# A change to a kernel

A Trainium2 kernel in raw Bass. Each change is traced through the code before it is run; then its result is given, and at the end why.

## The inputs

From the reference program:

~~~python
kernel_name = 'mk_adaln_d2_jaxref_r8_42ce68'
~~~

The reference program's inputs, by name, type and shape:

~~~text
L0_attn_x: float32 [2, 1024, 128]
L0_attn_W_rvk: float32 [384, 128]
L0_attn_W_out: float32 [128, 128]
L0_attn_time_decay: float32 [128]
L0_attn_time_first: float32 [128]
L0_ffn_Wr: float32 [128, 8]
L0_ffn_br: float32 [8]
L0_ffn_W1: float32 [8, 128, 512]
L0_ffn_b1: float32 [8, 512]
L0_ffn_W2: float32 [8, 512, 128]
L0_ffn_b2: float32 [8, 128]
L0_c: float32 [2, 128]
L0_wmod: float32 [128, 768]
L1_attn_time_maa_x: float32 [1, 1, 128]
L1_attn_time_maa_w: float32 [1, 1, 128]
L1_attn_time_maa_k: float32 [1, 1, 128]
L1_attn_time_maa_v: float32 [1, 1, 128]
L1_attn_time_maa_r: float32 [1, 1, 128]
L1_attn_time_maa_g: float32 [1, 1, 128]
L1_attn_maa_w1: float32 [128, 160]
L1_attn_maa_w2: float32 [5, 32, 128]
L1_attn_time_decay: float32 [1, 1, 128]
L1_attn_td_w1: float32 [128, 64]
L1_attn_td_w2: float32 [64, 128]
L1_attn_u: float32 [16, 8]
L1_attn_Wr: float32 [128, 128]
L1_attn_Wk: float32 [128, 128]
L1_attn_Wv: float32 [128, 128]
L1_attn_Wg: float32 [128, 128]
L1_attn_Wo: float32 [128, 128]
L1_attn_ln_g: float32 [128]
L1_attn_ln_b: float32 [128]
L1_ffn_W1: float32 [8, 512, 128]
L1_ffn_W2: float32 [8, 128, 512]
L1_ffn_Wr: float32 [8, 128]
L1_c: float32 [2, 128]
L1_wmod: float32 [128, 768]
~~~

## The kernel

This version passes the check below. Parts that the changes do not touch are left out, as marked.

~~~python
from contextlib import ExitStack
import numpy as np
import concourse.bass as bass
# ... lines 4 to 9 stand in the diff
P = 128
NB = 2
T = 1024
N = NB * T
BLK = 512
NBLK = N // BLK
BPB = T // BLK
# ... lines 17 to 27 left out
HK = 8
EMIX = 32
EDEC = 64
LN_EPS = 1e-5
# ... lines 32 to 37 stand in the diff
C_COND = 12
NCOL = 16
MIXES = ("w", "k", "v", "r", "g")
KVR_PAIR = ((0, 1, 3), (2, 0, 1))
TABLE = ("gelu_and_others", "silu_and_others")
STEP_ACC = 6
T_OUT0, T_LN1, T_ROUTE1 = 15, 18, 34
T_LN2, T_PROJ, PROJ_STEP = 9, 24, 3
T_GN, T_LN3, T_ROUTE3 = 2, 18, 34
def run(parts):
    for _ in parts:
        pass
def between(parts):
    due = [next(parts)]
    def after(step):
        while due[0] is not None and due[0] <= step:
# ... lines 54 to 59 stand in the diff
    run(other)
def program(nc, x_d, wrvk_d, wout0_d, cols_d, wmod_d, wp_d, b1_d, b2_d, br_d, wr_d,
            maaw1_d, maaw2_d, tdw1_d, tdw2_d, wproj_d, const_d, out_d, gate_d):
    with ExitStack() as ctx:
        def sb(name, shape, dt=F32):
            return ctx.enter_context(nc.sbuf_tensor(name, shape, dt))
        def sem(name):
            return ctx.enter_context(nc.semaphore(name))
# ... lines 68 to 74 left out
        g_hi = sb("g_hi", [P, RING, BLK], F32R)
        g_lo = sb("g_lo", [P, RING, BLK], F32R)
        sel = sb("sel", [P, HK, P], F32R)
        cols = sb("cols", [P, NCOL])
# ... lines 79 to 85 stand in the diff
        cond = sb("cond", [P, 2 * NB])
        one_c = sb("one_c", [P, 2, 2, NB])
        gate = sb("gate", [P, 2, 2, NB])
# ... lines 89 to 100 left out
        wproj = sb("wproj", [P, 5, P])
        consts = sb("consts", [P, 19, P])
        ident = consts[:, 17, :]
# ... lines 104 to 111 stand in the diff
        arena = sb("arena", [P, 26 * T + 8])
        at = [0]
        def view(width):
            a = arena[:, at[0]:at[0] + width]
            at[0] += width
# ... lines 117 to 119 left out
        ln_end = at[0]
# ... lines 121 to 124 left out
        at[0] = ln_end
# ... lines 126 to 131 left out
        A1 = [{k: view(T) for k in ("K", "R", "V", "G", "dec")}]
# ... lines 133 to 135 left out
        at[0] = ln_end
# ... lines 137 to 145 left out
        at[0] = state_end - T
# ... lines 147 to 149 left out
        s_x = [sem(f"x_loaded{i}") for i in range(NBLK)]; s_cols = sem("cols_loaded"); s_den = sem("attn0_denominator"); s_rden = sem("attn0_denominator_inverse"); s_ln = sem("log_taken"); s_small = sem("small_loaded"); s_mod_in = sem("mod_loaded")
        s_a0w = sem("attn0_weights_loaded"); s_const = sem("consts_loaded"); s_a1w = sem("attn1_weights_loaded")
        s_set = sem("constants_set")
        s_modps = sem("mod_products"); s_silu = sem("cond_silu"); s_mod = sem("mod_ready"); s_chain = sem("dve_chain")
        s_mean = sem("ln_mean"); s_xc = sem("ln_centred"); s_sq = sem("ln_squared"); s_var = sem("ln_var")
        s_std = sem("ln_std"); s_dg = sem("ln_inverse_on_diagonal"); s_rs = sem("ln_inverse_spread"); s_ge = sem("gn_inverse_expanded"); s_gr = sem("gn_inverse_spread"); s_h = sem("ln_h"); s_hsp = sem("ln_h_split")
        s_xup = sem("x_updated")
        s_kvr = sem("attn0_products"); s_ev0 = sem("attn0_evacuated"); s_pp = sem("attn0_running_max")
        s_arg = sem("attn0_exp_args"); s_argp = sem("attn0_pool_args"); s_exp = sem("attn0_exps")
        s_e2v = sem("attn0_weighted_values"); s_wkv = sem("attn0_wkv"); s_out0 = sem("attn0_out")
        s_wraw = [sem("w_raw_loaded0"), sem("w_raw_loaded1")]
        s_wsp = sem("w_split"); s_b1 = sem("bias1_placed")
        s_logit = sem("logits"); s_lev = sem("logits_shifted"); s_lexp = sem("logits_exp"); s_gate = sem("gates_ready")
        s_gT = sem("gates_turned"); s_gTs = sem("gates_turned_copied"); s_gdram = sem("gates_in_dram")
        s_g8 = sem("gates_rows_loaded"); s_gbc = [sem("gates_broadcast0"), sem("gates_broadcast1")]
        s_p1 = sem("first_products"); s_act = sem("hidden_activated"); s_lo = sem("hidden_low_part")
        s_p2 = sem("second_products"); s_ev = sem("expert_block_read"); s_bias2 = sem("bias2_products")
        s_mx = sem("attn1_proj_products"); s_mxa = sem("attn1_act_read"); s_mxd = sem("attn1_dve_read")
        s_xmx = sem("attn1_mixed_input"); s_xf = sem("attn1_mix_ready")
        s_ruk = sem("attn1_ruk"); s_dec = sem("attn1_decay"); s_acc = sem("expert_sum"); s_vsp = sem("attn1_v_split"); s_q = sem("attn1_q"); s_y0 = sem("attn1_y0")
# ... lines 170 to 176 stand in the diff
            b, o = i // BPB, (i % BPB) * BLK
            return H[:, b, 1 + o:1 + o + BLK]
        def ln_bank(l, b, i):
            return PP[:, (4 if (l, b) == (0, 1) else 6) + i, :]
        def side(i):
            return PP[:, 6 + i, :]
# ... lines 183 to 185 left out
        JOBS = [("mixA", "act"), ("mixB", "act"), ("Mw", "dve"), ("Mk", "dve"), ("td1", "act"), ("Mv", "dve"),
                ("k", "act"), ("td2", "act"), ("Mr", "dve"), ("v", "act"), ("Mg", "dve"), ("r", "act"), ("g", "act")]
        NACT = sum(r == "act" for _, r in JOBS)
        NDVE = len(JOBS) - NACT
        def read_count(b, idx, i):
            who = JOBS[idx][1]
            before = sum(r == who for _, r in JOBS[:idx])
            jobs = NACT if who == "act" else NDVE
            return (s_mxa if who == "act" else s_mxd), BPB * (jobs * b + before) + i + 1
        def job(name):
            return [n for n, _ in JOBS].index(name)
        ACC_HALF = BPB * (1 + NE)
        @block.sync
        def _(sp):
            sp.dma_start(cols[:], cols_d).then_inc(s_cols, 16)
# ... lines 201 to 221 left out
            def load_g(h, e, p):
# ... lines 223 to 225 left out
                src = gate_d[h, bass.ds(e, 1), :] if not isinstance(e, int) else gate_d[h, e:e + 1, :]
                sp.dma_start(gbc[:, p, :], src.rearrange("o n -> (o n)").partition_broadcast(P)).then_inc(s_gbc[p], 16)
            for h in range(HALVES):
# ... lines 229 to 231 left out
                if h == NB:
                    sp.wait_ge(s_yps, NB * HK)
# ... lines 234 to 247 left out
            for i in range(NBLK):
                sp.wait_ge(s_xup, 3 * NBLK + i + 1)
                sp.dma_start(blk(out_d, i), blk(x, i)).then_inc(s_done, 16)
            sp.wait_ge(s_done, 16 * NBLK)
        @block.gpsimd
        def _(pool):
# ... lines 254 to 266 stand in the diff
                    pool.wait_ge(s_p2, STEPS * (m - 1))
                pool.tensor_tensor(w_hi[:, p, :], w_raw[:, p, :], zero[:, 0:1].broadcast_to([P, 2 * FH]), ALU.add).then_inc(s_wsp, 1)
                pool.wait_ge(s_wsp, 2 * m + 1)
# ... lines 270 to 277 left out
            def attn0_values(b):
# ... lines 279 to 281 left out
                pool.tensor_tensor(A["K"], A["dE2"], A["V"], ALU.mult).then_inc(s_e2v, 1)
                pool.wait_ge(s_exp, 4 * b + 4)
                pool.tensor_tensor(A["p"], A["d2"], A["V"], ALU.mult).then_inc(s_e2v, 1)
# ... lines 285 to 290 left out
            for h in range(HALVES):
# ... lines 292 to 297 left out
                if h == NB - 1:
                    for n in range(NB * HK):
# ... lines 300 to 304 left out
                        pool.tensor_tensor(prod[n % 2], A1[n // HK]["R"], S[n % 2][:, 0:T], ALU.mult).then_inc(s_prod, 1)
        @block.scalar
        def _(act):
            act.dma_start(H[:, :, 1:1 + 6 * P], wmod_d).then_inc(s_mod_in, 16)
# ... lines 309 to 329 stand in the diff
                        act.wait_ge(s_kvr, 3 * b + n + 1)
                        act.activation(A0[b][name], pair(KVR_PAIR[b][n]), func).then_inc(s_ev0, 1)
                act.preload_act_table_set("natural_log_exp_and_others")
                for b in range(NB):
                    A = A0[b]
                    for name, (count, value) in (("dE1", (s_arg, 3 * b + 1)), ("dE2", (s_argp, 2 * b + 1)),
                                                 ("d2", (s_arg, 3 * b + 3)), ("d1", (s_argp, 2 * b + 2))):
                        act.wait_ge(count, value)
                        act.activation(A[name], A[name], ACT.Exp).then_inc(s_exp, 1)
                d, first = A0[0]["dE1"], A0[0]["dE2"]
                act.wait_ge(s_den, 1)
                act.activation(first, d, ACT.Ln).then_inc(s_ln, 1)
# ... lines 342 to 348 stand in the diff
                act.preload_act_table_set(TABLE[h // NB])
            def experts(h, beside=None):
                F = h // NB
                def step(n, s, e):
# ... lines 353 to 357 left out
                    if F == 0:
                        p = (s // STEPS) % 2
                        if s % STEPS == 0:
                            act.activation(b1e[:, p, :], b1[:, bass.ds(e * NC, NC)], ACT.Copy).then_inc(s_b1, 1)
                        act.wait_ge(s_b1, NE * h + e + 1)
                        kw = dict(bias=b1e[:, p, s % NC:s % NC + 1])
                    func = ACT.Gelu if F == 0 else ACT.Silu
# ... lines 365 to 371 left out
                if h == NB:
                    act.wait_ge(s_yps, NB * HK)
                if beside:
                    for i in range(BODIES):
                        body(i)
# ... lines 377 to 391 stand in the diff
                        if name == "mixA":
                            act.activation(blk(mixA[b], i), src, ACT.Tanh).then_inc(s_mxa, 1)
                        elif name == "mixB":
                            act.activation(blk(mixB[b], i)[0:EMIX], src[0:EMIX], ACT.Tanh).then_inc(s_mxa, 1)
# ... lines 396 to 447 stand in the diff
        @block.tensor
        def _(pe):
            pe.wait_ge(s_silu, 1)
# ... lines 451 to 457 left out
            def layer_norm(l, b, t=0):
                k0 = NBLK * l + BPB * b
                yield t
                for i in range(BPB):
                    if l == 0:
                        pe.wait_ge(s_x[BPB * b + i], 16)
                        pe.wait_ge(s_set, 2)
# ... lines 465 to 471 stand in the diff
                        last = pe.matmul(ln_bank(l, b, i)[:, n:n + 1], blk(sq[b], i)[:, n * P:(n + 1) * P],
                                         jmean[:, 0:1], start=True, stop=True)
                    last.then_inc(s_var, 1)
                yield t + 8
                for i in range(BPB):
                    pe.wait_ge(s_dg, k0 + i + 1)
                    pe.matmul(ln_bank(l, b, i), ones[:], blk(sq[b], i), start=True, stop=True).then_inc(s_rs, 1)
# ... lines 479 to 490 left out
            def attn0_out(b, t=0):
# ... lines 492 to 497 left out
                for i in range(BPB):
                    pe.matmul(side(i), wout0[:], blk(A0[b]["p"], i), start=True, stop=True).then_inc(s_out0, 1)
            def route(h, t=0):
                F, b = h // NB, h % NB
                yield t
                pe.wait_ge(s_h, NBLK * (2 * F + 1) + BPB * (b + 1))
                pe.wait_ge(s_small, 16 * 4)
                for n in range(NT):
                    last = pe.matmul(PP[:, 6, n * NE:(n + 1) * NE], H[:, b, 1 + n * P:1 + (n + 1) * P], wr[:, F, :],
                                     start=True, stop=True)
                last.then_inc(s_logit, 1)
                yield t + 11
                pe.wait_ge(s_gate, h + 1)
                pe.wait_ge(s_const, 16)
                pe.transpose(PP[0:NT * NE, 7, 0:P], sm3[:, 5, :, :].rearrange("p t e -> p (t e)"), ident).then_inc(s_gT, 1)
            def stage1(h, i, s):
# ... lines 514 to 522 left out
                if c == 0:
                    pe.wait_ge(s_hsp, 2 * (NBLK * F + k + 1))
# ... lines 525 to 545 left out
            def experts(h, beside=None, joined=False):
                def body(i, last=False):
                    for s in range(BODY):
# ... lines 549 to 551 left out
                        if h < NB and isinstance(i, int) and i == 0 and s == STEP_ACC:
                            pe.wait_ge(s_g8, 16 * (h + 1))
                            for k in range(BPB):
                                pe.matmul(side(k), b2[:], blk(g8, k)[0:NE], start=True, stop=True).then_inc(s_bias2, 1)
# ... lines 556 to 564 left out
            def attn1_proj(b, t=0):
                for idx, (name, reader) in enumerate(JOBS):
                    yield t + PROJ_STEP * idx
                    for i in range(BPB):
                        if idx:
                            pe.wait_ge(*read_count(b, idx - 1, i))
                        rows = P
                        if name in ("mixA", "mixB"):
                            pe.wait_ge(s_xmx, BPB * b + i + 1)
                            lhs, rows = (maaw1[:, 0:P], P) if name == "mixA" else (maaw1[:, P:5 * EMIX], EMIX)
                            src = y0[b]
                        elif name[0] == "M":
                            f = MIXES.index(name[1])
                            if f < 4:
                                pe.wait_ge(*read_count(b, 0, i))
                                lhs, src = maaw2[f * EMIX:(f + 1) * EMIX, :], mixA[b][f * EMIX:(f + 1) * EMIX]
                            else:
                                pe.wait_ge(*read_count(b, 1, i))
                                lhs, src = maaw2g[:], mixB[b][0:EMIX]
                        elif name == "td1":
                            pe.wait_ge(s_xf, BPB * 5 * b + i + 1)
                            lhs, src, rows = tdw1[:], xf[b][0], EDEC
                        elif name == "td2":
                            pe.wait_ge(*read_count(b, job("td1"), i))
                            lhs, src = tdw2[:], td1[b][0:EDEC]
                        else:
                            f = MIXES.index(name)
                            pe.wait_ge(s_xf, BPB * (5 * b + f) + i + 1)
                            lhs, src = wproj[:, {"k": 0, "v": 1, "r": 2, "g": 3}[name], :], xf[b][f % 2]
                        pe.matmul(side(i)[0:rows], lhs, blk(src, i), start=True, stop=True).then_inc(s_mx, 1)
            def attn1_state(b):
                def bonus():
                    pe.wait_ge(s_ruk, b + 1)
                    pe.wait_ge(s_mxa, BPB * NACT * (b + 1))
                    for i in range(BPB):
                        last = pe.matmul(PP[:, 4 + i, :], headones, blk(yy[b], i), start=True, stop=True)
                    last.then_inc(s_q, 1)
                def spread(j):
                    n = b * HK + j
                    pe.wait_ge(s_vsp, 2 * (b + 1))
                    if n >= 2:
                        pe.wait_ge(s_kv, n - 1)
                    for i in range(BPB):
                        at0 = PP[:, 2 * (n % 2) + i, :]
                        pe.matmul(at0, sel[:, j, :], blk(h_lo, BPB * b + i), start=True, stop=False)
                        last = pe.matmul(at0, sel[:, j, :], blk(h_hi, BPB * b + i), start=False, stop=True)
                    last.then_inc(s_vb, 1)
                def gather(j):
                    n = b * HK + j
                    pe.wait_ge(s_prod, n + 1)
                    if j == 0:
                        pe.wait_ge(s_y0, b + 1)
                    for i in range(BPB):
                        last = pe.matmul(PP[:, 4 + i, :], consts[:, HK + j, :], blk(prod[n % 2], i),
                                         start=(j == 0), stop=(j == HK - 1), skip_group_check=True)
                    last.then_inc(s_yps, 1)
                if b:
                    pe.wait_ge(s_y, b)
                spread(0)
                bonus()
                spread(1)
                for j in range(HK):
                    yield
                    if j + 2 < HK:
                        spread(j + 2)
                    gather(j)
            def group_norm(b, t=0):
                heads = P // HK
                yield t
# ... lines 634 to 647 stand in the diff
                        last = pe.matmul(side(i)[:, n * P:(n + 1) * P], blk(yy[b], i)[:, n * P:(n + 1) * P], ident,
                                         start=True, stop=True)
                    last.then_inc(s_gr, 1)
                yield t + 12
                for i in range(BPB):
                    pe.wait_ge(s_yn, BPB * b + i + 1)
                    pe.matmul(side(i), wproj[:, 4, :], blk(y0[b], i), start=True, stop=True).then_inc(s_out1, 1)
            run(layer_norm(0, 0))
            run(layer_norm(0, 1))
            attn0()
            run(attn0_out(0))
            run(layer_norm(1, 0))
            run(route(0))
            for s in range(LOOK):
                stage1(0, 0, s)
            def rest0():
                yield from attn0_out(1, T_OUT0)
                yield from layer_norm(1, 1, T_LN1)
                yield from route(1, T_ROUTE1)
            experts(0, between(rest0()), joined=True)
# ... lines 668 to 683 stand in the diff
            def rest1():
                yield from group_norm(1, T_GN)
                yield from layer_norm(3, 1, T_LN3)
                yield from route(3, T_ROUTE3)
# ... lines 688 to 690 left out
        def _(dve):
            chain = [0]
            def link(ins):
                chain[0] += 1
                ins.then_inc(s_chain, 1)
                dve.wait_ge(s_chain, chain[0])
            def col(c):
                return cols[:, c:c + 1]
            dve.wait_ge(s_modps, 1)
            link(dve.tensor_copy(mod[:].rearrange("p l j b -> p (l j b)"), PP[:, 0, 0:2 * 6 * NB]))
            for l in range(2):
                sc, ga = mod[:, l, 1:6:3, :], mod[:, l, 2:6:3, :]
                dve.tensor_scalar(one_c[:, l], sc, 1.0, None, ALU.add).then_inc(s_mod, 1)
                link(dve.tensor_scalar(gate_sgn[:, l], ga, 0.0, 2.0, ALU.is_ge, ALU.mult))
                link(dve.tensor_scalar(gate_sgn[:, l], gate_sgn[:, l], -1.0, None, ALU.add))
                link(dve.tensor_tensor(gate_abs[:, l], gate_sgn[:, l], ga, ALU.mult))
                dve.scalar_tensor_tensor(gate[:, l], gate_abs[:, l], GATE_FLOOR, gate_sgn[:, l], ALU.max, ALU.mult).then_inc(s_mod, 1)
            dve.wait_ge(s_silu, 2)
# ... lines 709 to 729 stand in the diff
                    k = BPB * b + i
                    dve.wait_ge(s_rs, k0 + i + 1)
                    link(dve.scalar_tensor_tensor(blk(xc[b], i), blk(xc[b], i), one_c[:, L, half, b:b + 1],
                                                  ln_bank(l, b, i), ALU.mult, ALU.mult))
                    dve.tensor_scalar(h_blk(k), blk(xc[b], i), mod[:, L, 3 * half, b:b + 1], None, ALU.add).then_inc(s_h, 1)
                    if half:
                        yield t + 11 + 2 * i
                        dve.wait_ge(s_h, k0 + i + 1)
                        dve.tensor_copy(blk(h_hi, k), h_blk(k)).then_inc(s_hsp, 1)
                        dve.wait_ge(s_hsp, 2 * (NBLK * L + k) + 1)
                        dve.tensor_tensor(blk(h_lo, k), h_blk(k), blk(h_hi, k).bitcast(F32), ALU.subtract).then_inc(s_hsp, 1)
            def attn0_exponents(b):
# ... lines 742 to 747 left out
                dve.tensor_tensor_scan(A["pp"][:, 1:T + 1], wdec[:, 0:1].broadcast_to([P, T]), A["K"], NEG_BIG,
                                       ALU.add, ALU.max).then_inc(s_pp, 1)
# ... lines 750 to 752 left out
                dve.scalar_tensor_tensor(A["p"], A["K"], col(C_U0), prev, ALU.add, ALU.max).then_inc(s_arg, 1)
                dve.wait_ge(s_arg, 3 * b + 2)
                dve.scalar_tensor_tensor(A["d2"], A["K"], col(C_U0), A["p"], ALU.add, ALU.subtract).then_inc(s_arg, 1)
            def attn0_denominator(b):
# ... lines 757 to 765 left out
                dve.tensor_tensor(A["dE1"], A["dE1"], A["d2"], ALU.add).then_inc(s_den, 1)
# ... lines 767 to 773 left out
            def attn0_quotient0():
# ... lines 775 to 779 left out
                dve.scalar_tensor_tensor(A["p"], A["d1"], -1.0, A["R"], ALU.mult, ALU.mult).then_inc(s_wkv, 1)
            def attn0_quotient1(t):
# ... lines 782 to 788 left out
                link(dve.tensor_tensor(A["d1"], A["d1"], A["dE1"], ALU.mult))
                yield t + 9
                dve.wait_ge(s_ev0, 6)
                dve.tensor_tensor(A["p"], A["d1"], A["R"], ALU.mult).then_inc(s_wkv, 1)
            def attn0_add(b, t=0):
                yield t
                for i in range(BPB):
                    k = BPB * b + i
                    dve.wait_ge(s_out0, k + 1)
                    dve.scalar_tensor_tensor(blk(x, k), side(i), gate[:, 0, 0, b:b + 1], blk(x, k),
                                             ALU.mult, ALU.add).then_inc(s_xup, 1)
            def over_experts(k):
                return small[:, k, :].unsqueeze(2).broadcast_to([P, NT, NE])
# ... lines 802 to 808 stand in the diff
                else:
                    link(dve.tensor_copy(sm3[:, 0], logits))
                link(dve.tensor_reduce(small[:, 0, :], sm3[:, 0], AX_X, ALU.max))
# ... lines 812 to 814 left out
                link(dve.tensor_reduce(small[:, 1, :], sm3[:, 1], AX_X, ALU.add))
                link(dve.reciprocal(small[:, 2, :], small[:, 1, :]))
                link(dve.tensor_tensor(sm3[:, 0], sm3[:, 1], over_experts(2), ALU.mult))
                def pick(k, onehot):
                    link(dve.tensor_reduce(small[:, k, :], sm3[:, 0], AX_X, ALU.max))
                    link(dve.tensor_tensor(sm3[:, 2], sm3[:, 0], over_experts(k), ALU.is_equal))
                    link(dve.tensor_tensor(sm3[:, 2], sm3[:, 2], ranks, ALU.mult))
# ... lines 822 to 838 left out
                dve.tensor_tensor(gout, sm3[:, 3], sm3[:, 4], ALU.add).then_inc(s_gate, 1)
# ... lines 840 to 850 left out
            def read_block(h, i, r):
# ... lines 852 to 856 left out
                dve.tensor_tensor(etmp[:, r % 2, :], PP[:, 4 + r % 2, :], blk(gbc[:, p, :], r % BPB), ALU.mult).then_inc(s_ev, 1)
            def add_block(h, i, r):
                q = BPB * 2 * i + r
                at = blk(acc, BPB * (h % NB) + r % BPB)
                dve.wait_ge(s_ev, BPB * NE * h + q + 1)
                dve.wait_ge(s_acc, ACC_HALF * h + q + 1)
                dve.tensor_tensor(at, at, etmp[:, r % 2, :], ALU.add).then_inc(s_acc, 1)
            def start_sum(h):
                for k in range(BPB):
                    at = blk(acc, BPB * (h % NB) + k)
                    if h < NB:
                        dve.wait_ge(s_bias2, BPB * h + k + 1)
                        dve.tensor_copy(at, side(k)).then_inc(s_acc, 1)
                    else:
                        dve.memset(at, 0.0).then_inc(s_acc, 1)
            def finish(h):
# ... lines 873 to 876 left out
                for k in range(BPB * b, BPB * (b + 1)):
                    dve.wait_ge(s_acc, ACC_HALF * (h + 1) - BPB + k % BPB + 1)
                    dve.scalar_tensor_tensor(blk(x, k), blk(acc, k), gate[:, F, 1, b:b + 1], blk(x, k),
                                             ALU.mult, ALU.add).then_inc(s_xup, 1)
# ... lines 881 to 903 left out
            def attn1_proj(b, t=0):
                yield t
                for i in range(BPB):
                    h = h_blk(BPB * b + i)
                    hprev = H[:, b, i * BLK:(i + 1) * BLK]
                    dve.wait_ge(s_h, 2 * NBLK + BPB * (b + 1))
                    link(dve.tensor_tensor(blk(xx[b], i), hprev, h, ALU.subtract))
                    dve.scalar_tensor_tensor(blk(y0[b], i), blk(xx[b], i), col(C_MAA), h, ALU.mult, ALU.add).then_inc(s_xmx, 1)
# ... lines 912 to 918 stand in the diff
                        at = blk(xf[b][f % 2], i)
                        if f >= 2:
                            dve.wait_ge(s_mx, BPB * (len(JOBS) * b + users[f - 2]) + i + 1)
                        dve.wait_ge(s_mx, BPB * (len(JOBS) * b + idx) + i + 1)
                        dve.scalar_tensor_tensor(at, side(i), col(C_MAA + 1 + f), blk(xx[b], i), ALU.add,
                                                 ALU.mult).then_inc(s_mxd, 1)
                        dve.wait_ge(*read_count(b, idx, i))
                        dve.tensor_tensor(at, at, h_blk(BPB * b + i), ALU.add).then_inc(s_xf, 1)
                    f += 1
            def attn1_state(b):
                A = A1[b]
                def outer(j):
# ... lines 931 to 934 left out
                    dve.tensor_tensor(kv[b][n % 3], A["K"], pair(n % 2), ALU.mult).then_inc(s_kv, 1)
                def state(j):
# ... lines 937 to 940 left out
                    dve.tensor_tensor_scan(S[n % 2][:, 1:T + 1], A["dec"], kv[b][n % 3], 0.0, ALU.mult,
                                           ALU.add).then_inc(s_S, 1)
                hi, lo = h_hi[:, b * T:(b + 1) * T], h_lo[:, b * T:(b + 1) * T]
                dve.wait_ge(s_mxa, BPB * NACT * (b + 1))
                dve.wait_ge(s_mx, BPB * len(JOBS) * (b + 1))
                dve.wait_ge(s_dec, BPB * (b + 1))
# ... lines 947 to 949 left out
                dve.tensor_copy(hi, A["V"]).then_inc(s_vsp, 1)
                dve.wait_ge(s_vsp, 2 * b + 1)
# ... lines 952 to 958 stand in the diff
                dve.tensor_tensor(y0[b], A["V"], pair(2), ALU.mult).then_inc(s_y0, 1)
                for j in range(HK):
                    yield
                    if j + 1 < HK:
# ... lines 963 to 965 left out
                dve.wait_ge(s_yps, HK * (b + 1))
                dve.wait_ge(s_y0, b + 1)
# ... lines 968 to 991 stand in the diff
                    dve.scalar_tensor_tensor(blk(x, k), side(i), gate[:, 1, 0, b:b + 1], blk(x, k),
                                             ALU.mult, ALU.add).then_inc(s_xup, 1)
            run(layer_norm(0, 0))
            run(layer_norm(0, 1))
            attn0_exponents(0)
            attn0_exponents(1)
            run(attn0_denominator(0))
            run(attn0_numerator(0))
            attn0_quotient0()
            run(attn0_denominator(1))
            run(attn0_add(0))
            run(layer_norm(1, 0))
            run(route(0))
            def rest0():
                yield from attn0_numerator(1, 0)
                yield from attn0_quotient1(3)
                yield from attn0_add(1, T_OUT0 + 1)
                yield from layer_norm(1, 1, T_LN1)
                yield from route(1, T_ROUTE1)
            experts(0, between(rest0()))
            def start1():
                yield from layer_norm(2, 0, T_LN2)
# ... lines 1014 to 1026 stand in the diff
                yield from route(3, T_ROUTE3)
            dve.wait_ge(s_yps, NB * HK)
            experts(2, between(rest1()))
            experts(3, before=finish(2))
            run(finish(3))
def kernel(**inputs):
    import concourse.bacc as _bacc
    from concourse import mybir as _mybir
    from concourse.bass_utils import run_bass_kernel_spmd as _run
# ... lines 1036 to 1039 left out
    cols = np.zeros((P, NCOL), f32)
# ... lines 1041 to 1093 left out
~~~

## The check

Each version is built for the chip and then run in the instruction-level simulator with its race detector on. The run must end, and the outputs must be finite and agree with the reference within bounds. A version can fail by a data race, a semaphore race, a deadlock, NaN or inf, wrong values, a read of memory that it has not written, or a refusal by the build. The simulator fills memory that was never written with NaN and refuses most reads of bytes that still belong to an earlier tile.

## Change 1, to the kernel above

~~~diff
--- before.py
+++ after.py
@@ -4,6 +4,7 @@
 from concourse import mybir
 F32 = mybir.dt.float32
 F32R = mybir.dt.float32r
+I32 = mybir.dt.int32
 ALU = mybir.AluOpType
 ACT = mybir.ActivationFunctionType
 AX_X = mybir.AxisListType.X
@@ -32,6 +33,7 @@
 GN_EPS = 1e-5 * 8 ** 2
 NEG_BIG = -1e38
 GATE_FLOOR = 0.25
+ROOT_START = float(0x5F3759DF)
 C_TD0, C_U0 = 0, 1
 C_MAA = 2
 C_TD1, C_U1, C_LNG, C_LNB = 8, 9, 10, 11
@@ -54,6 +56,7 @@
             due[0] = next(parts, None)
     return after
 def weave(one, other, ratio):
+    next(other)
     for _ in one:
         for _ in range(ratio):
             next(other, None)
@@ -79,7 +82,6 @@
         wrvk = sb("wrvk", [P, 3 * P])
         wout0 = sb("wout0", [P, P])
         jmean = sb("jmean", [P, P])
-        eps = sb("eps", [P, 2])
         mod = sb("mod", [P, 2, 6, NB])
         gate_abs = sb("gate_abs", [P, 2, 2, NB])
         gate_sgn = sb("gate_sgn", [P, 2, 2, NB])
@@ -104,8 +106,8 @@
         headones = consts[:, 16, :]
         ranks = consts[:, 18, 0:NT * NE].rearrange("p (t e) -> p t e", e=NE)
         ones = sb("ones", [P, P])
-        ln_rs = sb("ln_rs", [P, NBLK, BLK // P])
-        gn_rs = sb("gn_rs", [P, NB, BPB, BLK // P, P // HK])
+        ln_rs = sb("ln_rs", [P, 3, BPB, BLK // P])
+        gn_rs = sb("gn_rs", [P, 3, BPB, BLK // P, P // HK])
         headmean = sb("headmean", [P, P])
         small = sb("small", [P, 12, NT])
         sm3 = sb("sm3", [P, 6, NT, NE])
@@ -170,7 +172,7 @@
         s_vb = sem("attn1_v_spread"); s_kv = sem("attn1_kv"); s_S = sem("attn1_state"); s_prod = sem("attn1_r_state")
         s_yps = sem("attn1_y_added"); s_y = sem("attn1_y"); s_gm = sem("gn_mean"); s_gc = sem("gn_centred")
         s_gs = sem("gn_squared"); s_gv = sem("gn_var"); s_gd = sem("gn_std"); s_yn = sem("attn1_gated")
-        s_out1 = sem("attn1_out"); s_done = sem("out_stored")
+        s_wexp = sem("attn1_decay_rate"); s_G = sem("attn1_output_gate"); s_out1 = sem("attn1_out"); s_done = sem("out_stored")
         def blk(ap, i):
             return ap[:, i * BLK:(i + 1) * BLK]
         def h_blk(i):
@@ -254,13 +256,11 @@
             pool.memset(jmean[:], 1.0 / P).then_inc(s_set, 1)
             pool.memset(ones[:], 1.0).then_inc(s_set, 1)
             pool.memset(zero[:], 0.0).then_inc(s_set, 1)
-            pool.memset(eps[:, 0:1], LN_EPS).then_inc(s_set, 1)
-            pool.memset(eps[:, 1:2], GN_EPS).then_inc(s_set, 1)
             pool.memset(H[:, :, 0:1], 0.0).then_inc(s_set, 1)
             pool.wait_ge(s_const, 16)
             pool.tensor_copy(sel[:], consts[:, 0:HK, :]).then_inc(s_set, 1)
             pool.tensor_scalar(headmean[:], headones, 1.0 / HK, None, ALU.mult).then_inc(s_set, 1)
-            pool.wait_ge(s_set, 8)
+            pool.wait_ge(s_set, 6)
             def split_w(m, p, k):
                 pool.wait_ge(s_wraw[p], 16 * (k + 1))
                 if not (isinstance(m, int) and m < 2):
@@ -309,21 +309,12 @@
             act.wait_ge(s_cols, 16)
             act.activation(cond[:], cols[:, C_COND:C_COND + 2 * NB], ACT.Silu).then_inc(s_silu, 1)
             act.activation(wdec[:], cols[:, C_TD0:C_TD0 + 1], ACT.Exp).then_inc(s_silu, 1)
-            def layer_norm(l, b, t=0, table=None):
+            def layer_norm(l, b, t=0):
                 k0 = NBLK * l + BPB * b
-                yield t + 2
-                act.wait_ge(s_set, 4)
+                yield t + 3
                 for i in range(BPB):
                     act.wait_ge(s_xc, k0 + i + 1)
                     act.activation(blk(sq[b], i), blk(xc[b], i), ACT.Square).then_inc(s_sq, 1)
-                yield t + 4
-                act.preload_act_table_set("sqrt_and_others")
-                for i in range(BPB):
-                    act.wait_ge(s_var, k0 + i + 1)
-                    act.activation(ln_rs[:, BPB * b + i, :], ln_bank(l, b, i)[:, 0:BLK // P], ACT.Sqrt,
-                                   bias=eps[:, 0:1]).then_inc(s_std, 1)
-                if table:
-                    act.preload_act_table_set(table)
             def attn0():
                 for b in range(NB):
                     for n, (name, func) in enumerate((("K", ACT.Copy), ("V", ACT.Copy), ("R", ACT.Sigmoid))):
@@ -342,7 +333,7 @@
                 act.wait_ge(s_ln, 1)
                 act.activation(first, first, ACT.Exp, scale=-1.0).then_inc(s_rden, 1)
             def route(h, t=0):
-                yield t + 2
+                yield t + 3
                 act.preload_act_table_set("exp_and_others")
                 act.wait_ge(s_lev, h + 1)
                 act.activation(sm3[:, 1, :, :], sm3[:, 0, :, :], ACT.Exp).then_inc(s_lexp, 1)
@@ -377,15 +368,11 @@
                 else:
                     with act.Fori(0, BODIES) as i:
                         body(i)
-            def attn1_proj(b, t=0, table=None):
+            def attn1_proj(b, t=0):
                 for idx, (name, reader) in enumerate(JOBS):
-                    yield t + PROJ_STEP * idx + 1
+                    yield t + PROJ_STEP * idx + 2
                     if reader != "act":
                         continue
-                    if name == "td2":
-                        act.preload_act_table_set("exp_and_others")
-                    if name == "g":
-                        act.preload_act_table_set("silu_and_others")
                     for i in range(BPB):
                         src = side(i)
                         act.wait_ge(s_mx, BPB * (len(JOBS) * b + idx) + i + 1)
@@ -396,52 +383,56 @@
                         elif name == "td1":
                             act.activation(blk(td1[b], i)[0:EDEC], src[0:EDEC], ACT.Tanh).then_inc(s_mxa, 1)
                         elif name == "td2":
-                            act.activation(blk(A1[b]["dec"], i), src, ACT.Exp,
-                                           bias=cols[:, C_TD1:C_TD1 + 1]).then_inc(s_mxa, 1)
-                            act.wait_ge(*read_count(b, idx, i))
-                            act.activation(blk(A1[b]["dec"], i), blk(A1[b]["dec"], i), ACT.Exp,
-                                           scale=-1.0).then_inc(s_dec, 1)
+                            act.activation(blk(A1[b]["dec"], i), src, ACT.Copy).then_inc(s_mxa, 1)
                         elif name == "g":
-                            act.activation(blk(A1[b]["G"], i), src, ACT.Silu).then_inc(s_mxa, 1)
+                            act.activation(blk(A1[b]["G"], i), src, ACT.Copy).then_inc(s_mxa, 1)
                         else:
                             act.activation(blk(A1[b][name.upper()], i), src, ACT.Copy).then_inc(s_mxa, 1)
-                    if table and name in ("td2", "g"):
-                        act.preload_act_table_set(table)
-            def group_norm(b, t=0, table=None):
-                yield t + 2
+            def decay(b):
+                act.preload_act_table_set("exp_and_others")
+                for i in range(BPB):
+                    at = blk(A1[b]["dec"], i)
+                    act.wait_ge(*read_count(b, job("td2"), i))
+                    act.activation(at, at, ACT.Exp, bias=cols[:, C_TD1:C_TD1 + 1]).then_inc(s_wexp, 1)
+                for i in range(BPB):
+                    at = blk(A1[b]["dec"], i)
+                    act.wait_ge(s_wexp, BPB * b + i + 1)
+                    act.activation(at, at, ACT.Exp, scale=-1.0).then_inc(s_dec, 1)
+            def gates1(b):
+                act.preload_act_table_set(TABLE[1])
+                for i in range(BPB):
+                    act.wait_ge(*read_count(b, job("g"), i))
+                    act.activation(blk(A1[b]["G"], i), blk(A1[b]["G"], i), ACT.Silu).then_inc(s_G, 1)
+            def group_norm(b, t=0):
+                yield t + 3
                 for i in range(BPB):
                     act.wait_ge(s_gc, BPB * b + i + 1)
                     act.activation(blk(yy[b], i), blk(y0[b], i), ACT.Square).then_inc(s_gs, 1)
-                yield t + 4
-                act.preload_act_table_set("sqrt_and_others")
-                act.wait_ge(s_set, 5)
-                for i in range(BPB):
-                    act.wait_ge(s_gv, BPB * b + i + 1)
-                    act.activation(gn_rs[:, b, i].rearrange("p t h -> p (t h)"), side(i)[:, 0:BLK // HK],
-                                   ACT.Sqrt, bias=eps[:, 1:2]).then_inc(s_gd, 1)
-                if table:
-                    act.preload_act_table_set(table)
             for b in range(NB):
                 run(layer_norm(0, b))
             attn0()
             run(layer_norm(1, 0))
             run(route(0))
             def rest0():
-                yield from layer_norm(1, 1, T_LN1, TABLE[0])
+                yield from layer_norm(1, 1, T_LN1)
                 yield from route(1, T_ROUTE1)
             experts(0, between(rest0()))
             def start1():
-                yield from layer_norm(2, 0, T_LN2, TABLE[0])
-                yield from attn1_proj(0, T_PROJ, TABLE[0])
+                yield from layer_norm(2, 0, T_LN2)
+                yield from attn1_proj(0, T_PROJ)
             experts(1, between(start1()))
+            decay(0)
             run(layer_norm(2, 1))
             run(attn1_proj(1))
+            decay(1)
+            gates1(0)
+            gates1(1)
             run(group_norm(0))
             run(layer_norm(3, 0))
             run(route(2))
             def rest1():
-                yield from group_norm(1, T_GN, TABLE[1])
-                yield from layer_norm(3, 1, T_LN3, TABLE[1])
+                yield from group_norm(1, T_GN)
+                yield from layer_norm(3, 1, T_LN3)
                 yield from route(3, T_ROUTE3)
             experts(2, between(rest1()))
             experts(3)
@@ -465,7 +456,7 @@
                     else:
                         pe.wait_ge(s_xup, k0 - NBLK + i + 1)
                     pe.matmul(ln_bank(l, b, i), jmean[:], blk(x, BPB * b + i), start=True, stop=True).then_inc(s_mean, 1)
-                yield t + 3
+                yield t + 4
                 for i in range(BPB):
                     pe.wait_ge(s_sq, k0 + i + 1)
                     for n in range(BLK // P):
@@ -634,14 +625,14 @@
                 for i in range(BPB):
                     pe.wait_ge(s_y, b + 1)
                     pe.matmul(side(i), headmean[:], blk(yy[b], i), start=True, stop=True).then_inc(s_gm, 1)
-                yield t + 3
+                yield t + 4
                 for i in range(BPB):
                     pe.wait_ge(s_gs, BPB * b + i + 1)
                     for n in range(BLK // P):
                         last = pe.matmul(side(i)[:, n * heads:(n + 1) * heads], blk(yy[b], i)[:, n * P:(n + 1) * P],
                                          headmean[:, 0:P:HK], start=True, stop=True)
                     last.then_inc(s_gv, 1)
-                yield t + 7
+                yield t + 8
                 for i in range(BPB):
                     pe.wait_ge(s_ge, BPB * b + i + 1)
                     for n in range(BLK // P):
@@ -668,16 +659,18 @@
             def start1():
                 yield T_LN2
                 pe.wait_ge(s_a1w, 16 * 6)
-                pe.wait_ge(s_set, 8)
+                pe.wait_ge(s_set, 6)
                 yield from layer_norm(2, 0, T_LN2)
                 yield from attn1_proj(0, T_PROJ)
             experts(1, between(start1()))
-            run(layer_norm(2, 1))
-            run(attn1_proj(1))
-            run(attn1_state(0))
-            run(attn1_state(1))
-            run(group_norm(0))
-            run(layer_norm(3, 0))
+            def join1():
+                yield from layer_norm(2, 1)
+                yield from attn1_proj(1)
+            weave(attn1_state(0), join1(), 2)
+            def normed0():
+                yield from group_norm(0)
+                yield from layer_norm(3, 0)
+            weave(attn1_state(1), normed0(), 1)
             run(route(2))
             for s in range(LOOK):
                 stage1(NB, 0, s)
@@ -709,21 +702,29 @@
             link(dve.tensor_scalar(wdec[:], wdec[:], -1.0, None, ALU.mult))
             dve.wait_ge(s_mod, 4)
             dve.wait_ge(s_const, 16)
+            def inverse_root(at):
+                v, y, w = at
+                link(dve.tensor_scalar(y.bitcast(I32), v.bitcast(I32), -0.5, ROOT_START, ALU.mult, ALU.add))
+                for _ in range(3):
+                    link(dve.scalar_tensor_tensor(w, y, -0.5, v, ALU.mult, ALU.mult))
+                    link(dve.tensor_tensor(w, w, y, ALU.mult))
+                    link(dve.scalar_tensor_tensor(y, w, 1.5, y, ALU.add, ALU.mult))
             def layer_norm(l, b, t=0):
                 half, L = l % 2, l // 2
                 k0 = NBLK * l + BPB * b
-                yield t + 1
+                yield t + 2
                 for i in range(BPB):
                     dve.wait_ge(s_mean, k0 + i + 1)
                     dve.tensor_tensor(blk(xc[b], i), blk(x, BPB * b + i), ln_bank(l, b, i), ALU.subtract).then_inc(s_xc, 1)
                 yield t + 6
                 for i in range(BPB):
-                    k = BPB * b + i
-                    dve.wait_ge(s_std, k0 + i + 1)
-                    link(dve.reciprocal(ln_rs[:, k, :], ln_rs[:, k, :]))
+                    dve.wait_ge(s_var, k0 + i + 1)
+                    link(dve.tensor_scalar(ln_rs[:, 0, i, :], ln_bank(l, b, i)[:, 0:BLK // P], LN_EPS, None, ALU.add))
+                inverse_root([ln_rs[:, n].rearrange("p k t -> p (k t)") for n in range(3)])
+                for i in range(BPB):
                     dve.tensor_tensor(blk(sq[b], i).rearrange("p (t n) -> p t n", n=P),
                                       ident.unsqueeze(1).broadcast_to([P, BLK // P, P]),
-                                      ln_rs[:, k, :].unsqueeze(2).broadcast_to([P, BLK // P, P]),
+                                      ln_rs[:, 1, i, :].unsqueeze(2).broadcast_to([P, BLK // P, P]),
                                       ALU.mult).then_inc(s_dg, 1)
                 for i in range(BPB):
                     yield t + 10 + 2 * i
@@ -802,7 +803,7 @@
             def route(h, t=0):
                 F = h // NB
                 logits = PP[:, 6, 0:NT * NE].rearrange("p (t e) -> p t e", e=NE)
-                yield t + 1
+                yield t + 2
                 dve.wait_ge(s_logit, h + 1)
                 if F == 0:
                     link(dve.tensor_tensor(sm3[:, 0], logits, br[:].unsqueeze(1).broadcast_to([P, NT, NE]), ALU.add))
@@ -912,7 +913,7 @@
                 users = [job(n) for n in ("td1", "k", "v", "r", "g")]
                 f = 0
                 for idx, (name, reader) in enumerate(JOBS):
-                    yield t + PROJ_STEP * idx + 1
+                    yield t + PROJ_STEP * idx + 2
                     if reader != "dve":
                         continue
                     for i in range(BPB):
@@ -952,7 +953,6 @@
                 dve.tensor_tensor(lo, A["V"], hi.bitcast(F32), ALU.subtract).then_inc(s_vsp, 1)
                 if b:
                     dve.wait_ge(s_S, HK * b)
-                    dve.wait_ge(s_gr, BPB * (b - 1)) if b > 1 else None
                 dve.scalar_tensor_tensor(yy[b], A["R"], col(C_U1), A["K"], ALU.mult, ALU.mult).then_inc(s_ruk, 1)
                 outer(0)
                 dve.wait_ge(s_q, b + 1)
@@ -968,24 +968,28 @@
                 dve.tensor_tensor(yy[b], y0[b], pair(2), ALU.add).then_inc(s_y, 1)
             def group_norm(b, t=0):
                 k0 = BPB * b
-                yield t + 1
+                yield t + 2
                 for i in range(BPB):
                     dve.wait_ge(s_gm, k0 + i + 1)
                     dve.wait_ge(s_y, b + 1)
                     dve.tensor_tensor(blk(y0[b], i), blk(yy[b], i), side(i), ALU.subtract).then_inc(s_gc, 1)
-                for i in range(BPB):
-                    yield t + 5 + i
-                    dve.wait_ge(s_gd, k0 + i + 1)
-                    link(dve.reciprocal(gn_rs[:, b, i], gn_rs[:, b, i]))
+                yield t + 6
+                for i in range(BPB):
+                    dve.wait_ge(s_gv, k0 + i + 1)
+                    link(dve.tensor_scalar(gn_rs[:, 0, i].rearrange("p t h -> p (t h)"), side(i)[:, 0:BLK // HK],
+                                           GN_EPS, None, ALU.add))
+                inverse_root([gn_rs[:, n].rearrange("p k t h -> p (k t h)") for n in range(3)])
+                for i in range(BPB):
                     dve.tensor_copy(blk(yy[b], i).rearrange("p (t h k) -> p t h k", h=P // HK, k=HK),
-                                    gn_rs[:, b, i].unsqueeze(3).broadcast_to([P, BLK // P, P // HK, HK])).then_inc(s_ge, 1)
-                for i in range(BPB):
-                    yield t + 9 + i
+                                    gn_rs[:, 1, i].unsqueeze(3).broadcast_to([P, BLK // P, P // HK, HK])).then_inc(s_ge, 1)
+                for i in range(BPB):
+                    yield t + 10 + i
                     dve.wait_ge(s_gr, k0 + i + 1)
+                    dve.wait_ge(s_G, k0 + i + 1)
                     link(dve.scalar_tensor_tensor(blk(y0[b], i), blk(y0[b], i), col(C_LNG), side(i), ALU.mult, ALU.mult))
                     dve.scalar_tensor_tensor(blk(y0[b], i), blk(y0[b], i), col(C_LNB), blk(A1[b]["G"], i), ALU.add,
                                              ALU.mult).then_inc(s_yn, 1)
-                yield t + 13
+                yield t + 14
                 for i in range(BPB):
                     k = BPB * b + i
                     dve.wait_ge(s_out1, k + 1)
@@ -1014,13 +1018,15 @@
                 yield from attn1_proj(0, T_PROJ)
             experts(1, between(start1()), before=finish(0))
             run(finish(1))
-            run(layer_norm(2, 1))
-            run(attn1_proj(1))
-            run(attn1_state(0))
-            run(attn1_state(1))
-            run(group_norm(0))
-            run(layer_norm(3, 0))
-            run(route(2))
+            def join1():
+                yield from layer_norm(2, 1)
+                yield from attn1_proj(1)
+            weave(attn1_state(0), join1(), 2)
+            def normed0():
+                yield from group_norm(0)
+                yield from layer_norm(3, 0)
+                yield from route(2)
+            weave(attn1_state(1), normed0(), 1)
             def rest1():
                 yield from group_norm(1, T_GN)
                 yield from layer_norm(3, 1, T_LN3)
~~~

### Trace

1. Hunks in order.
- `I32`, `ROOT_START`: constants for an integer-seeded inverse root.
- `weave`: adds `next(other)` at its start.
- `eps` goes; `ln_rs` becomes [P,3,2,4] and `gn_rs` [P,3,2,4,16], neither indexed by batch.
- New semaphores `s_wexp`, `s_G`.
- Pool: two memsets fewer, `s_set` target 8 to 6.
- ACT: Sqrt steps removed; td2 and g become Copy; new `decay`, `gates1`; slots move by one.
- PE: slots move; state(0) is woven with `join1`, state(1) with `normed0`.
- DVE: `inverse_root`, layer norm, group norm (with an `s_G` wait), slots, and the same two weaves, `normed0` also holding route(2).

2. Is `s_set` still right? The increments in order are jmean 1, ones 2, zero 3, H column 4, sel 5, headmean 6. PE's `wait_ge(s_set, 2)` covers jmean and ones. Its `wait_ge(s_set, 6)` in start1 covers sel and headmean before the spread and group-norm matmuls. The removed ACT waits 4 and 5 guarded eps, which has no printed reader left. Any `s_set` wait in omitted lines cannot be seen.

3. Does `inverse_root` compute 1/sqrt? Seed: int(v)·(-0.5)+1597463007. The Trainium skill says VectorE converts integers to fp32 and is exact only below 2^24, so the seed is off by tens of units near 2^30, about 1e-5 relative, against the formula's own 3.4 %. Each round does w=-0.5·y·v, w=w·y, y=(w+1.5)·y, which is Newton. Error goes 3e-2, 2e-3, 5e-6, then fp32 rounding. v is a mean square plus eps, so positive.
Shapes: `ln_rs[:, n]` flattens to 8 contiguous values and `gn_rs[:, n]` to 128. All three operands are fp32 SBUF, and every write is a `link`, so each dependent read waits. Slot 0 is written for i=0,1 first, with PSUM as the only tensor input.

4. Are the removed `s_std`/`s_gd` waits replaced? DVE now waits `s_var`/`s_gv` itself for both blocks before it overwrites `sq` or `yy`, which the PE variance matmuls read. The PE's spread into `ln_bank` waits `s_dg`, issued after the linked PSUM reads. Sharing `ln_rs` across batches involves DVE alone. Its last reader raises `s_dg`, which PE waits on before `s_rs`, and DVE waits `s_rs` before the next norm.

5. New ACT operands. `decay(0)` waits read_count of td2, then Exp in place with the bias, then waits `s_wexp` 1, 2 and applies Exp(-x), raising `s_dec` 1, 2. For b=1 the values are 3, 4. DVE state waits `s_dec, BPB*(b+1)`. G: Copy, then Silu after read_count of g; `s_G` reaches 2, then 4; DVE waits `k0+i+1` before using G. No raw value reaches a consumer. exp_and_others holds tanh, which proj(1) needs.

6. Slots inside experts. Layer norm: PE t, DVE t+2, ACT t+3, PE t+4, DVE t+6, PE t+8, DVE t+10. Each waits on an earlier slot. Projection: PE t+3·idx waits for the reader of idx-1 at t+3·idx-1. The last part moves from 61 to 62. The step total is in omitted lines; a total of exactly 62 would drop a part, but nothing printed suggests it.

7. First weave: can it deadlock? PE's `join1` has 3+13 parts; state yields 8 times, two parts each, so 16.
- PE round 1: spread(0), bonus, spread(1), mean, var. DVE round 1: split V, ruk, outer(0), y0, then xc (needs mean), the root and dg (needs var). ACT supplies the squares after decay(0), which precedes them.
- PE round 2: spread(2) needs `s_kv` 1; gather(0) needs `s_prod` 1, so state(0), reached in DVE round 2 going by the loop's visible shape; then rs, then mixA, which needs `s_xmx` from DVE round 3. DVE round 3 needs `s_vb` 3, raised by spread(2) at the start of PE round 2. No cycle.
- Middle: PE round 5 ends with k, which needs the read of Mv in DVE round 6; that round needs `s_vb` 6 from spread(5), already issued at the head of round 5.
- Last: PE round 8 does r (needs Mg read, DVE round 8, which needs spread(7) from PE round 7), then g. After that gather(7) and `s_y`. It ends.

8. Second weave. PE parts: gm, gv, gr, out1, mean, var, rs in rounds 1 to 7. DVE: gc, ge, yn, yn, x update, xc, dg, first h in rounds 1 to 8. PE round 4 (out1) needs both yn, DVE round 4, which needs spread(3) of PE round 3. PE round 5 (mean) needs `s_xup` 9, 10 from DVE round 5, which needs spread(4) at the head of PE round 4. PE round 7 (rs) needs dg of DVE round 7, which needs spread(6) of PE round 6. Nothing waits backwards. ACT has finished gates1 before group_norm(0).

9. PSUM sharing. Spread uses banks 0 to 3, bonus and gather 4 and 5, norms and projections 6 and 7. Bank 6/7 reuse by mean of layer_norm(2,1): bonus(0) before it waits `s_mxa` for all of proj(0). gm of group_norm(0): bonus(1) likewise waits for proj(1). Layer_norm(3,0) waits `s_xup` 9, raised by the DVE read of out1. bonus(1) overwrites banks 4 and 5 only after `wait_ge(s_y, 1)`. Route(2) on DVE lies beyond the nine woven parts, so it issues after `s_y` 2, and the PE waits `s_gate` 3 before leaving route(2).

10. SBUF aliasing. State(0) now writes kv[0], S, prod while proj(1) uses mixA[1], xf[1], xx[1]. The arena rewinds with `at[0] = ln_end` and `state_end - T`; those views are in omitted lines, so disjointness cannot be shown. Printed hints: these buffers carry a batch index, kv included, except S and prod, which are indexed by n % 2. State(1) against group_norm(0): yy[0], G[0] were already live through state(1) before. Layer_norm(3,0) writes h_hi of batch 0 after `s_y` 1, when its spreads are done.

11. The dropped `s_gr` line ran only for b > 1, never. Space grows by about 0.5 KiB per partition, and semaphores by two.

12. Weighing: no certain fault appears on printed lines. The riskiest new access is state(0)'s kv[0]/S beside proj(1)'s work buffers, left open by omitted views and so the chief route to a race. G read early is the riskiest access that a printed line closes, by `dve.wait_ge(s_G, k0 + i + 1)`. The forecast is a pass.

Verdict before the run: it passes the check (chance of passing: 69 in 100).

### Result

The version passed the check.

## Why change 1 passed

A near version deadlocked:

~~~text
DeadlockException: Deadlock detected!
simulate(): machine quiescent with 12 timeline(s) still parked — deadlock:
  Core 0: DVE waits for PE, PE waits for PL, PL waits for DVE.
  The program has branches, so an instruction said to be still to come may never run.
  Core 0: DVE is stuck at I-6092 (EventSemaphore, just before kernel.py:974): gn_mean (Sem176) is 0 and must be >= 1. PE I-3682 (Matmult, kernel.py:626) would add 1, but comes 3 instructions after I-3678, where PE is stuck; 3 more instructions would add to it.
[cut]
~~~

From that version to this one:

~~~diff
--- before.py
+++ after.py
@@ -57,4 +57,5 @@
     return after
 def weave(one, other, ratio):
+    next(other)
     for _ in one:
         for _ in range(ratio):
@@ -670,6 +671,6 @@
                 yield from group_norm(0)
                 yield from layer_norm(3, 0)
-                yield from route(2)
             weave(attn1_state(1), normed0(), 1)
+            run(route(2))
             for s in range(LOOK):
                 stage1(NB, 0, s)
@@ -1026,5 +1027,5 @@
                 yield from layer_norm(3, 0)
                 yield from route(2)
-            weave(attn1_state(1), normed0(), 2)
+            weave(attn1_state(1), normed0(), 1)
             def rest1():
                 yield from group_norm(1, T_GN)
~~~

The easiest place to break is the second weave. DVE's `normed0` must not run ahead of PE's, because from round 2 on PE issues its part after a `gather`.

Each generator passed as `other` begins with a bare `yield`, so its first `next` does no work. In the near version neither weave was primed, and DVE used ratio 2 against PE's 1. DVE round 1 took the empty part and then `dve.wait_ge(s_gm, k0 + i + 1)`. PE round 1 took only the empty part, and its mean matmul came in round 2, after `gather(0)`. That gather waits for Pool's `s_prod`, the product for `s_S`, and DVE issues that scan only in round 2.

The message shows this ring: DVE at gn_mean 0 needing 1, PE on PL, PL on DVE. The PE wait is likely `s_prod`, which the message does not name.

Now both engines run `weave(attn1_state(1), normed0(), 1)`, and `next(other)` drops the empty part. PE round 1 ends with the mean, before any gather, and DVE round 1 reads it.

By the code, ratio 1 alone would also escape; priming alone would not, since `s_gv` would fall in PE round 2 (neither run). The rule comes from the code: a wait must not precede, in its own queue, work that its producer needs.

On a chip. No chip run of this version is shown, and a pass in the simulator leaves that open.

The trace in hindsight. Step 8 decided it: it lays out the parts round by round at ratio 1, gm in PE round 1 and gc in DVE round 1. Recounted: PE 4 + 3 parts, DVE 5 + 6, eight rounds on PE and nine on DVE; `s_xup` 9 and 10 hold. It does not dwell on round 1, where the near version stuck, nor on `next(other)`, though its counts already assume it. Step 7's 3+13 parts against 8 × 2 are right too.

Step 10 rested on left-out arena views and step 6 on the unseen step total; the pass settles both for the simulator, with the race detector on. Step 2's unseen `s_set` waits are settled likewise.

To carry over. When two engines interleave generators in rounds, list each engine's parts per round, counting the empty part before a first `yield`. Then check that no wait comes ahead of work in its own queue that the awaited producer depends on.
